# A change to a kernel

A Trainium2 kernel in raw Bass. Each change is traced through the code before it is run; then its result is given, and at the end why.

## The inputs

From the reference program:

~~~python
kernel_name = 'mk_gnn_resnorm_d2_gnn_r8_ac1039'
_drawn_inputs = setup_inputs
def setup_inputs(seed: int=0):
    np.random.seed(seed)
    _w = jnp.asarray
    def _rec_inputs():
        import jax
        import jax.numpy as jnp
        _gk = jax.random.key(seed)
        x = -0.0009044 + 1 * jax.random.normal(jax.random.fold_in(_gk, 1), (12500, 32), jnp.float32)
        src = jax.random.randint(jax.random.fold_in(_gk, 2), (400000,), 0, 12500, jnp.int32)
        dst = jax.random.randint(jax.random.fold_in(_gk, 3), (400000,), 0, 12500, jnp.int32)
        _o = jnp.argsort(dst, stable=True)
        src = src[_o]
        dst = dst[_o]
        edge_attr_32 = -9.77346e-05 + 0.999888 * jax.random.normal(jax.random.fold_in(_gk, 12), (400000, 32), jnp.float32)
        return (x, src, dst, edge_attr_32)
    x, src, dst, edge_attr_32 = _rec_inputs()
    def _L0_gnn_setup():
        import jax, jax.numpy as jnp
        import numpy as np
        N_NODES = 6250
        N_EDGES = 200000
        D_FEAT = 32
        key = jax.random.key(seed)
        k1, k2, k3, k4 = jax.random.split(key, 4)
        node_feat = jax.random.normal(k1, (N_NODES, D_FEAT), dtype=jnp.float32)
        edge_feat = jax.random.normal(k2, (N_EDGES, D_FEAT), dtype=jnp.float32)
        eps = jnp.zeros((1,), dtype=jnp.float32)
        src = jax.random.randint(k3, (N_EDGES,), 0, N_NODES, dtype=jnp.int64)
        dst = jax.random.randint(k4, (N_EDGES,), 0, N_NODES, dtype=jnp.int64)
        return {'node_feat': node_feat, 'edge_feat': edge_feat, 'eps': eps, 'src': src, 'dst': dst}
    _L0_gnn_all = _L0_gnn_setup()
    _L0_gnn_in = {k: v for k, v in _L0_gnn_all.items() if k in ('eps',)}
    del _L0_gnn_all
    def _L1_gnn_setup():
        import jax, jax.numpy as jnp
        import numpy as np
        N_NODES = 12500
        key = jax.random.key(seed)
        k1, k2, k3 = jax.random.split(key, 3)
        node_f = jax.random.normal(k1, (N_NODES, 32), dtype=jnp.float32)
        src = jax.random.randint(k2, (200000,), 0, N_NODES, dtype=jnp.int64)
        dst = jax.random.randint(k3, (200000,), 0, N_NODES, dtype=jnp.int64)
        return {'node_f': node_f, 'src': src, 'dst': dst}
    _L1_gnn_all = _L1_gnn_setup()
    _L1_gnn_in = {k: v for k, v in _L1_gnn_all.items() if k in ()}
    del _L1_gnn_all
    return {'x': x, 'src': src, 'dst': dst, 'edge_attr_32': edge_attr_32, 'L0_gnn_eps': _L0_gnn_in['eps']}
def setup_inputs(seed=0):
    import zlib
    import numpy as np
    out = dict(_drawn_inputs(seed))
    spreads = {}
    factors = {}
    for name, (base, spread) in spreads.items():
        noise = np.random.default_rng([zlib.crc32(name.encode()), seed]).standard_normal(out[name].shape)
        drawn = base * np.exp(spread * noise) if base else spread * noise
        out[name] = jnp.asarray(drawn.astype(out[name].dtype))
    for name, factor in factors.items():
        out[name] = (out[name] * factor).astype(out[name].dtype)
    return out
~~~

## The kernel

This version passes the check below. Parts that the changes do not touch are left out, as marked.

~~~python
import concourse.bass as bass
from concourse import mybir
from contextlib import ExitStack
F32, BF16, F16, I32, U32 = mybir.dt.float32, mybir.dt.bfloat16, mybir.dt.float16, mybir.dt.int32, mybir.dt.uint32
ALU = mybir.AluOpType
ACT = mybir.ActivationFunctionType
AX = mybir.AxisListType
P = 128
PARTS = 3
SPAN = 7
LN_EPS = 1e-5
ROUND = 12582912.0
def build(nc, x, src, dst, edge, eps, out, table, x1):
    N, D = x.shape
    E = src.shape[0]
    J = 25
    GE = P * J
    G = E // GE
    W = P
    C = -(-N // P)
    DE = D + 1
    D3 = PARTS * D
# ... lines 23 to 37 stand in the diff
            return (lambda name, shape, dt=F32: stack.enter_context(nc.sbuf_tensor(name, shape, dt)),
                    lambda name: stack.enter_context(nc.psum_tensor(name, [P, 512], F32)))
        sb, pb = allocators(ctx)
        def sem(name):
            return ctx.enter_context(nc.semaphore(name))
        iota_i = sb("iota_i", [P, P], I32)
        iota = sb("iota", [P, P])
        iota_b = sb("iota_b", [P, P], BF16)
# ... lines 46 to 50 left out
        fold = sb("fold", [D3, D])
        ones = sb("ones", [P, 1])
# ... lines 53 to 56 left out
        acc = sb("acc", [D3, P * C + W])
        r_out = sb("r_out", [P, C])
        r_in = sb("r_in", [P, C])
        x_parts = sb("x_parts", [P, C, D3], BF16)
        hi_all = sb("hi_all", [P, J, NC])
        key_all = sb("key_all", [P, J, NC])
# ... lines 63 to 69 stand in the diff
        s_const = sem("s_const")
        s_x = sem("s_x")
        s_prep = sem("s_prep")
        s_in = [sem(f"s_in{k}") for k in range(2)]
        s_rows = [sem(f"s_rows{k}") for k in range(2)]
        s_late = sem("s_late")
        s_mark = sem("s_mark")
        s_v = sem("s_v")
        s_a = sem("s_a")
# ... lines 79 to 85 left out
            def __call__(self, ins):
                ins.then_inc(self.s, 1)
                self.n += 1
                return self.n
        V, A, PE, GP = Tally(s_v), Tally(s_a), Tally(s_pe), Tally(s_gp)
        def last_dim(ap, n):
# ... lines 92 to 112 stand in the diff
        keys_i = hi_all[:, :, :].rearrange("p j g -> p (j g)")[:, 0:KEYS].bitcast(I32)
        with nc.Block() as block:
            @block.gpsimd
            def _(gp):
                gp.iota(iota_i[:, :], [[1, P]], base=0, channel_multiplier=0).then_inc(s_const, 1)
                gp.iota(col_i[:, :], [[0, 1]], base=0, channel_multiplier=1).then_inc(s_const, 1)
                gp.iota(keys_i, [[1, KEYS]], base=0, channel_multiplier=0).then_inc(s_const, 1)
            @block.vector
            def _(ve):
                V(ve.memset(zero_bf[:, :], 0.0))
                V(ve.memset(ones[:, :], 1.0))
# ... lines 124 to 127 left out
                V(ve.tensor_copy(iota_b[:, :], iota_i[:, :]))
                V(ve.tensor_copy(col[:, :], col_i[:, :]))
                for q, m in enumerate((D, SPAN)):
                    n = V(ve.tensor_scalar(high[:, q:q + 1], col_i[:, :], 0.5 - m / 2, 1.0 / m, ALU.add, ALU.mult))
                ve.wait_ge(s_v, n)
                n = V(ve.tensor_scalar(high[:, :], high[:, :], ROUND, ROUND, ALU.add, ALU.subtract))
                V(ve.tensor_scalar(ident[:, :], iota[:, :], col[:, 0:1], None, ALU.is_equal))
                ve.wait_ge(s_v, n)
                for q, m in enumerate((D, SPAN)):
                    n = V(ve.scalar_tensor_tensor(low[:, q:q + 1], high[:, q:q + 1], -float(m), col[:, :], ALU.mult, ALU.add))
                ve.wait_ge(s_v, n)
# ... lines 139 to 150 stand in the diff
                dst_t = sb("dst_t", [P, 2, J], I32)
                base_t = sb("base_t", [P, 2, 1], I32)
                edge_t = sb("edge_t", [P, 2, J, D])
                rows = sb("rows", [P, 2, J, D])
                msg = sb("msg", [P, J, DE])
                rel = sb("rel", [P, J])
                quot = sb("quot", [P, J])
                s_hi = sb("s_hi", [P, J])
                s_lo = sb("s_lo", [P, J])
                dst_hot = sb("dst_hot", [P, J, W])
                hi_hot = sb("hi_hot", [P, J, P], BF16)
                lo_hot = sb("lo_hot", [P, J, C], BF16)
                c_dst = sb("c_dst", [NC, J, P], I32)
                c_src = sb("c_src", [NC, J, P], I32)
                c_rel = sb("c_rel", [NC, J, P])
                c_hi = sb("c_hi", [NC, J, P])
                c_key = c_src[:, :, :].bitcast(F32)
                first = sb("first", [J, NC])
# ... lines 169 to 173 left out
                agg = pb("agg")[0:DE, 0:W]
                turn = [pb(f"turn{k}") for k in range(2)]
                misc = pb("misc")
                iota_ps = pb("iota_ps")[:, 0:P]
                edge_ps = own.enter_context(nc.psum_tensor("edge_ps", [P, 1024], F32))[:, 0:J * D].rearrange("p (j d) -> p j d", d=D)
                s_edge = sem("s_edge")
                VG = 10
                PIECES = [(0, J - CH), (J - CH, J)]
                TB = 512 // NC
                ROUNDS = [(what, t, min(TB, J - t)) for what in range(2) for t in range(0, J, TB)]
                def prepare_dve(ve):
                    def after(ins):
                        ve.wait_ge(s_v, V(ins))
# ... lines 187 to 190 left out
                    ve.wait_ge(s_prep, 64)
# ... lines 192 to 211 left out
                    V(ve.tensor_scalar(lost1[:, :], misc[0:1, 2 * NC:2 * NC + 1], 0.0, None, ALU.is_gt))
                    return n_keys, n_pick, n_bad
                def prepare_pe(te):
                    te.wait_ge(s_v, n_keys)
                    for k, (what, t, m) in enumerate(ROUNDS):
                        if k >= 2:
                            te.wait_ge(s_a, k - 1)
                        for q in range(m):
                            turned = (c_hi[:, :, :], c_key)[what][:, t + q, :]
                            last = te.transpose(turn[k % 2][:, q * NC:(q + 1) * NC], turned, ident[0:NC, 0:NC])
                        PE(last)
                    te.wait_ge(s_v, n_bad)
                    for h in range(2):
                        te.matmul(misc[0:HS[h], h * NC:(h + 1) * NC], pick[:, h, 0:HS[h]], first[:, :], start=True, stop=True)
                    PE(te.matmul(misc[0:1, 2 * NC:2 * NC + 1], bad[:, :], ones[0:NC, :], start=True, stop=True))
                with nc.Block() as block:
                    @block.vector
                    def _(ve):
# ... lines 230 to 280 stand in the diff
                            sp.dma_start(x_0[p0:p1, :, :].rearrange("p c d -> p (c d)"),
# ... lines 282 to 305 stand in the diff
                        for k, (what, t, m) in enumerate(ROUNDS):
# ... lines 307 to 338 stand in the diff
            LAST = max(NC + 1, NG)
            pairs = min(NC, NG) // 2 - 1
            def each(engine, step, last):
                step(0, 0, 0)
                step(1, 1, 0)
                with engine.Fori(0, pairs) as i:
                    for slot in range(2):
                        step(i * 2 + (2 + slot), slot, i + 1)
                for k in range(2 + 2 * pairs, last + 1):
                    step(k, k % 2, k // 2)
            def within(k, lo, hi):
                return not isinstance(k, int) or lo <= k <= hi
            with ExitStack() as own:
                sb, pb = allocators(own)
                src_t = sb("src_1", [P, 2, JG], I32)
                dst_t = sb("dst_1", [P, 2, JG], I32)
                base_t = sb("base_1", [P, 2, 1], I32)
                rows = sb("rows_1", [P, 2, JG, D3], BF16)
                rel = sb("rel_1", [P, JG])
                dst_hot = sb("dst_hot_1", [P, JG, W], BF16)
                reach = sb("reach", [P, 2, NG])
                ends = sb("ends", [P, 2])
                outside = sb("outside", [P, 1])
                hi_g = sb("hi_g", [P, 2, J])
                key_g = sb("key_g", [P, 2, J])
                hi_hot = sb("hi_hot_1", [P, 2, CH, P], BF16)
# ... lines 365 to 367 left out
                slots = sb("slots", [max(HS), 2, D])
                place_hot = sb("place_hot", [max(HS), 2, W])
                built = [own.enter_context(nc.psum_tensor(f"built{k}", [P, 2, 512], F32)) for k in range(3)]
                applied = pb("applied")[0:D3, 0:J * SPAN]
                shared = pb("shared")
                agg = shared[0:D3, 0:W]
                small = shared[:, W:512]
                slot_ps = small[0:max(HS), 0:2 * D]
                put = small[0:D, 2 * D:2 * D + W]
                l_in = [sem(f"l_in{k}") for k in range(2)]
                l_rows = [sem(f"l_rows{k}") for k in range(2)]
                l_hot = sem("l_hot")
                l_rel = sem("l_rel")
# ... lines 381 to 384 left out
                l_moved = sem("l_moved")
# ... lines 386 to 391 left out
                l_reach = sem("l_reach")
                l_prod = sem("l_prod")
                RING = [t % 3 for t in range(J - 1)] + [1]
# ... lines 395 to 397 left out
                    return (counts[:, slot, :, t * SPAN:(t + 1) * SPAN].rearrange("p (h c) d -> p h c d", h=2),
                            built[RING[t]][:, :, 0:HK].rearrange("p h (c d) -> p h c d", d=SPAN))
                with nc.Block() as block:
                    @block.sync
                    def _(sp):
                        def step(g, slot, use):
# ... lines 404 to 410 stand in the diff
                        def step(g, slot, use):
                            gp.wait_ge(l_in[slot], (use + 1) * 48)
                            gp.sem_inc(s_mark, 1)
# ... lines 414 to 420 stand in the diff
                        ve.sem_inc(l_moved, 1)
                        def step(k, slot, use):
                            hot = within(k, 0, NG - 1)
                            adding = within(k, 1, NG)
                            building = within(k, 0, NC - 1)
# ... lines 426 to 433 stand in the diff
                                r = (slot + q) % 2
                                if not (isinstance(k, int) and k * J + q * CH < 2 * CH):
                                    ve.wait_ge(l_built, k * J + (q * CH - CH))
                                ve.tensor_tensor(hi_hot[:, r, :, :], tiles_of(iota_b[:, :], CH), last_dim(hi_g[:, slot, q * CH:(q + 1) * CH], P), ALU.is_equal)
                                for t in range(CH):
                                    last = ve.tensor_scalar(key_hot[:, r, t, :], key_iota, key_g[:, slot, q * CH + t:q * CH + t + 1], None, ALU.is_equal)
                                last.then_inc(l_chunk, 1)
                            if building:
                                ve.tensor_copy(hi_g[:, slot, :], hi_all[:, :, bass.ds(k, 1)].squeeze(2)).then_inc(l_keys, 1)
                                ve.tensor_copy(key_g[:, slot, :], key_all[:, :, bass.ds(k, 1)].squeeze(2)).then_inc(l_keys, 1)
                                ve.wait_ge(l_keys, k * 2 + 2)
                            chunk(0)
                            if hot:
# ... lines 447 to 453 stand in the diff
                                ve.wait_ge(l_sum, k)
                                if within(k, 2, NG):
                                    ve.wait_ge(l_moved, k - 1)
                                window = acc[:, bass.ds(base, W)]
# ... lines 458 to 465 stand in the diff
                            if placing:
                                for h in range(2):
                                    ve.tensor_scalar(place_hot[0:HS[h], h, :], iota[0:HS[h], :], place[0:HS[h], h, bass.ds(k - 2, 1)], None, ALU.is_equal)
                                ve.wait_ge(l_slot, k - 1)
                                for h in range(2):
                                    last = ve.tensor_copy(slots[0:HS[h], h, :], slot_ps[0:HS[h], h * D:(h + 1) * D])
                                last.then_inc(l_place, 1)
                            chunk(3)
                            if hot:
                                dst_hots(HJ, JG).then_inc(l_hot, 1)
                            chunk(4)
                            if placing:
                                first = ve.value_load(first_i[0:1, bass.ds(k - 2, 1)], min_val=0, max_val=N - 1)
                                ve.wait_ge(l_put, k - 1)
                                ve.wait_ge(l_added, k if within(k, 2, NG) else NG)
                                window = acc[0:D, bass.ds(first, W)]
# ... lines 482 to 491 stand in the diff
                    def _(sc):
                        def step(k, slot, use):
                            if within(k, 0, NC - 1):
                                for t in range(J):
                                    if t == 0 and within(k, 2, NC - 1):
                                        sc.wait_ge(l_applied, k - 1)
                                    sc.wait_ge(l_built, k * J + (t + 1))
                                    sc.activation(*counts_of(slot, t), ACT.Copy).then_inc(l_counts, 1)
                            if within(k, 1, NC):
                                sc.wait_ge(l_applied, k)
                                if within(k, 2, NC):
                                    sc.wait_ge(l_slot, k - 1)
                                sc.activation(prod[:, :], applied[:, :], ACT.Copy).then_inc(l_prod, 1)
                        each(sc, step, LAST)
                    @block.tensor
                    def _(te):
                        def step(k, slot, use):
                            other = 1 - slot
                            other_use = use + slot
                            gathered = within(k, 1, NG)
                            building = within(k, 0, NC - 1)
                            applying = within(k, 1, NC)
                            placing = within(k, 2, NC + 1)
                            for t in range(J):
                                if building:
# ... lines 517 to 519 left out
                                    if not (isinstance(k, int) and k * J + t < since(t)):
                                        te.wait_ge(l_counts, k * J + (t + 1 - since(t)))
                                    for h in range(2):
                                        last = te.matmul(built[RING[t]][:, h, 0:HK], hi_hot[:, r, t % CH, :],
                                                         key_hot[:, r, t % CH, h * HK:(h + 1) * HK], start=True, stop=True)
                                    last.then_inc(l_built, 1)
                                if gathered and t == 0:
                                    te.wait_ge(l_rows[other], other_use * (16 * JG))
                                    te.wait_ge(l_hot, k)
                                    if within(k, 2, NG):
# ... lines 530 to 536 stand in the diff
                                        te.wait_ge(l_counts, k * J)
                                        if within(k, 2, NC):
                                            te.wait_ge(l_prod, k - 1)
                                    for c in range(C * (t - 1) // (J - 1), C * t // (J - 1)):
                                        last = te.matmul(applied[:, :], x_parts[:, c, :], counts[:, other, c, :], start=(c == 0), stop=(c == C - 1))
                                    if t == J - 1:
                                        last.then_inc(l_applied, 1)
                                if placing and t == 7:
                                    te.wait_ge(l_prod, k - 1)
                                    te.wait_ge(l_added, k if gathered else NG)
                                    te.wait_ge(l_moved, k - 1)
                                    for h in range(2):
                                        last = te.matmul(slot_ps[0:HS[h], h * D:(h + 1) * D], prod[:, h * HS[0]:h * HS[0] + HS[h]],
                                                         fold[:, :], start=True, stop=True)
                                    last.then_inc(l_slot, 1)
                                if placing and t == 18:
                                    te.wait_ge(l_place, k - 1)
                                    for h in range(2):
                                        last = te.matmul(put, slots[0:HS[h], h, :], place_hot[0:HS[h], h, :], start=(h == 0), stop=(h == 1))
# ... lines 556 to 562 stand in the diff
            assert groups * n * P == E
            src_t, dst_t, rows, rel, dst_hot, agg = buffers
            v0 = V.n
            g_in, g_rows, g_v, g_a, g_pe = (sem(f"g_{what}{layer}") for what in ("in", "rows", "v", "a", "pe"))
            B = 2 if layer == 0 else 1
            IN = 48 if layer == 0 else 32
            VT = B + 3 * C
            with nc.Block() as block:
                def when_lost(engine):
                    engine.wait_ge(s_v, v0)
                    said = engine.value_load(lost[D:DE, 0:1], min_val=0, max_val=1)
                    if layer == 1:
                        said = said + engine.value_load(lost1[:, :], min_val=0, max_val=1)
                    return engine.If(said > 0)
                @block.sync
                def _(sp):
# ... lines 579 to 594 stand in the diff
                        ve.memset(acc[:, :], 0.0).then_inc(g_v, 1)
                        with ve.Fori(0, groups) as g:
                            v = g * VT + 1
                            ve.wait_ge(g_in, (g + 1) * IN)
                            ve.tensor_copy(rel[:, 0:n], dst_t[:, 0, 0:n]).then_inc(g_v, 1)
                            if layer == 0:
                                ve.wait_ge(g_rows, (g + 1) * (16 * n))
                                ve.tensor_tensor(edge_t[:, 0, :, :], edge_t[:, 0, :, :], rows[:, 0, :, :], ALU.add).then_inc(g_v, 1)
                            with ve.Fori(0, C) as w:
                                u = v + B + w * 3
                                ve.wait_ge(g_v, u)
                                ve.tensor_tensor(dst_hot[:, 0:n, :], tiles_of(iota[:, :], n), last_dim(rel[:, 0:n], W), ALU.is_equal).then_inc(g_v, 1)
                                ve.wait_ge(g_v, u + 1)
                                ve.tensor_scalar(rel[:, 0:n], rel[:, 0:n], float(W), None, ALU.subtract).then_inc(g_v, 1)
                                ve.wait_ge(g_pe, g * C + w + 1)
                                window = acc[0:M, bass.ds(w * W, W)]
                                ve.tensor_tensor(window, window, agg[0:M, :], ALU.add).then_inc(g_v, 1)
                if layer == 0:
                    @block.scalar
                    def _(sc):
                        with when_lost(sc):
                            with sc.Fori(0, groups) as g:
                                sc.wait_ge(g_v, g * VT + 3)
                                sc.activation(msg[:, :, 0:D], edge_t[:, 0, :, :], ACT.Relu).then_inc(g_a, 1)
                @block.tensor
                def _(te):
                    with when_lost(te):
                        with te.Fori(0, groups) as g:
                            if layer == 0:
                                te.wait_ge(g_a, g + 1)
                            else:
                                te.wait_ge(g_rows, (g + 1) * (16 * n))
                            te.sem_inc(s_mark, 1)
                            with te.Fori(0, C) as w:
                                te.wait_ge(g_v, g * VT + w * 3 + (B + 2))
                                for j in range(n):
                                    lhs = msg[:, j, :] if layer == 0 else rows[:, 0, j, :]
                                    last = te.matmul(agg[0:M, :], lhs, dst_hot[:, j, :], start=(j == 0), stop=(j == n - 1))
                                last.then_inc(g_pe, 1)
# ... lines 634 to 655 left out
        def finish(layer, x_n):
            K, TC = (DE, 14) if layer == 0 else (D3, 5)
            rounds = [(c, min(TC, C - c)) for c in range(0, C, TC)]
            CUT = -(-len(rounds) // 2)
            with ExitStack() as own:
# ... lines 661 to 669 left out
                def add(engine, name, after, issue):
                    steps.append((engine, name, after, issue))
                def turned(te, k):
                    c0, n = rounds[k]
                    for t in range(n):
                        c = c0 + t
                        last = te.transpose(turn[k % 4][:, t * K:(t + 1) * K], acc[0:K, c:c + (P - 1) * C + 1:C], ident[0:K, 0:K])
# ... lines 677 to 693 left out
                for h, (c0, c1, last_round) in enumerate(parts):
# ... lines 695 to 701 left out
                    def step(engine, name, after, issue, h=h, q=q):
                        q.append((engine, f"{name} {'ab'[h]}", [f"{a} {'ab'[h]}" if isinstance(a, str) else f"{a[0]}" for a in after], issue))
# ... lines 704 to 721 left out
                    if layer == 0:
# ... lines 723 to 732 left out
                        step("sync", "table", [f"part {PARTS - 1}"], lambda sp, c0=c0, c1=c1: sp.dma_start(
                            table.rearrange("(p c) d -> p (c d)", c=C)[:, c0 * D3:c1 * D3], x_parts[:, c0:c1, :].rearrange("p c d -> p (c d)")).then_inc(s_out, 16))
                    step("vector", "output", ["rstd"], lambda ve, of=of, wide=wide: ve.tensor_tensor(of(x_n), of(y), wide(rstd), ALU.mult))
                    if layer == 0:
                        step("sync", "kept", ["output"], lambda sp, c0=c0, c1=c1: sp.dma_start(
                            x1.rearrange("(p c) d -> p (c d)", c=C)[:, c0 * D:c1 * D], x_n[:, c0:c1, :].rearrange("p c d -> p (c d)")).then_inc(s_out, 16))
                    else:
                        for n, (p0, p1) in enumerate(BANDS):
                            step("sync", f"stored {n}", ["output"] if n == 0 else [], lambda sp, c0=c0, c1=c1, p0=p0, p1=p1: sp.dma_start(
                                out[p0 * C:p1 * C, :].rearrange("(p c) d -> p (c d)", c=C)[:, c0 * D:c1 * D],
                                x_n[p0:p1, c0:c1, :].rearrange("p c d -> p (c d)")).then_inc(s_out, 16))
# ... lines 744 to 753 left out
                else:
                    add("sync", "x_n", [], lambda sp: sp.dma_start(x_n[:, :, :].rearrange("p c d -> p (c d)"), x1.rearrange("(p c) d -> p (c d)", c=C)).then_inc(s_x, 16))
# ... lines 756 to 772 left out
        hist = first_layer.enter_context(nc.psum_tensor("hist", [P, 512], F32))[:, 0:C]
# ... lines 774 to 794 left out
    table = nc.dram_tensor("table", (padded, PARTS * d), _mybir.dt.bfloat16, kind="Internal").ap()
# ... lines 796 to 799 left out
~~~

## The check

Each version is built for the chip and then run in the instruction-level simulator with its race detector on. The run must end, and the outputs must be finite and agree with the reference within bounds. A version can fail by a data race, a semaphore race, a deadlock, NaN or inf, wrong values, a read of memory that it has not written, or a refusal by the build. The simulator fills memory that was never written with NaN and refuses most reads of bytes that still belong to an earlier tile.

## Change 1, to the kernel above

~~~diff
--- before.py
+++ after.py
@@ -23,15 +23,18 @@
     TAIL = N - (P - 1) * C
     JG = 16
     BANDS = [(0, P - 16), (P - 16, P - 1)]
-    NG = 3 * J
-    NC = G - NG * JG // J
-    CE0 = NG * JG * P
+    M0, M1 = P - 1, P - 3
+    G0 = E // (M0 * J)
+    GE0, LAST0 = M0 * J, E - G0 * M0 * J
+    NG = 80
+    CE0 = NG * JG * M1
+    NC = (E - CE0) // GE
     KEYS = C * SPAN
     HK = KEYS // 2
     CH = 5
     HT = [13, J - 13]
     HS = [n * SPAN for n in HT]
-    assert G * GE == E and G % 2 == 1 and NC <= P and C % 2 == 0 and CE0 + NC * GE == E and CE0 % GE == 0
+    assert LAST0 == M1 * J and G0 % 2 == 1 and NC <= P and C % 2 == 0 and CE0 + NC * GE == E and CE0 % GE == 0
     assert 0 < TAIL <= C and HK <= 512 and max(HS) <= P and J % CH == 0 and J - 1 <= C and KEYS <= J * NC
     with ExitStack() as ctx:
         def allocators(stack):
@@ -63,7 +66,7 @@
         first_i = sb("first_i", [J, NC], I32)
         first_g = sb("first_g", [1, NG], I32)
         place = sb("place", [max(HS), 2, NC])
-        counted = sb("counted", [DE, G])
+        counted = sb("counted", [DE, G0 + 1])
         count = sb("count", [DE, 1])
         lost = sb("lost", [DE, 1], I32)
         lost1 = sb("lost1", [1, 1], I32)
@@ -92,21 +95,21 @@
             return ap.unsqueeze(2).to_broadcast([ap.shape[0], ap.shape[1], n])
         def tiles_of(ap, n):
             return ap.unsqueeze(1).to_broadcast([P, n, P])
-        def load_indices(sp, g, n, src_d, dst_d, base_d, s):
-            e0, ne = g * (n * P), n * P
-            sp.dma_start(src_d, src[bass.ds(e0, ne)].rearrange("(p j) -> p j", p=P)).then_inc(s, 16)
-            sp.dma_start(dst_d, dst[bass.ds(e0, ne)].rearrange("(p j) -> p j", p=P)).then_inc(s, 16)
+        def load_indices(sp, e0, m, n, src_d, dst_d, base_d, s):
+            ne = n * m
+            sp.dma_start(src_d[0:m, :], src[bass.ds(e0, ne)].rearrange("(p j) -> p j", p=m)).then_inc(s, 16)
+            sp.dma_start(dst_d[0:m, :], dst[bass.ds(e0, ne)].rearrange("(p j) -> p j", p=m)).then_inc(s, 16)
             if base_d is not None:
                 sp.dma_start(base_d, dst[bass.ds(e0, 1)].unsqueeze(0).to_broadcast([P, 1])).then_inc(s, 16)
-        def load_edges(sp, g, edge_d, s):
-            e0 = g * GE
-            sp.dma_start(edge_d.rearrange("p j d -> p (j d)"),
-                         edge[bass.ds(e0, GE), :].rearrange("(p j) d -> p (j d)", p=P)).then_inc(s, 16)
-        def gathers(gp, j0, j1, nodes, rows_d, src_d, s):
+        def load_edges(sp, e0, bands, edge_d, s):
+            for p0, p1 in bands:
+                sp.dma_start(edge_d[p0:p1, :, :].rearrange("p j d -> p (j d)"),
+                             edge[bass.ds(e0 + p0 * J, (p1 - p0) * J), :].rearrange("(p j) d -> p (j d)", p=p1 - p0)).then_inc(s, 16)
+        def gathers(gp, m, j0, j1, nodes, rows_d, src_d, s):
             for j in range(j0, j1):
                 gp.indirect_dma_start(
-                    rows_d[:, j, :], None, nodes,
-                    bass.IndirectOffsetOnAxis(ap=src_d[:, j:j + 1].bitcast(U32), axis=0),
+                    rows_d[0:m, j, :], None, nodes,
+                    bass.IndirectOffsetOnAxis(ap=src_d[0:m, j:j + 1].bitcast(U32), axis=0),
                 ).then_inc(s, 16)
         first_layer = ctx.enter_context(ExitStack())
         x_0 = first_layer.enter_context(nc.sbuf_tensor("x_0", [P, C, D], F32))
@@ -139,12 +142,13 @@
                 V(ve.tensor_scalar(fold[:, :], iota[0:D3, 0:D], low[0:D3, 0:1], None, ALU.is_equal))
         n_const = V.n
         def layer_0():
-            turns = G // 2
+            turns = (G0 - 1) // 2
             def both(engine, step):
                 with engine.Fori(0, turns) as i:
                     for slot in range(2):
-                        step(i, slot, i * 2 + slot)
-                step(turns, 0, G - 1)
+                        step(i, slot, i * 2 + slot, M0)
+                step(turns, 0, G0 - 1, M0)
+                step(turns, 1, G0, M1)
             with ExitStack() as own:
                 sb, pb = allocators(own)
                 src_t = sb("src_t", [P, 2, J], I32)
@@ -230,51 +234,51 @@
                         nonlocal n_keys, n_bad, v0
                         n_keys, _, n_bad = prepare_dve(ve)
                         v0 = V.n
-                        def step(i, slot, g):
+                        def step(i, slot, g, m):
                             v = g * VG + v0
-                            is_last = isinstance(g, int)
-                            ve.wait_ge(s_in[slot], (i + 1) * 64)
-                            ve.tensor_scalar(rel[:, :], dst_t[:, slot, :], base_t[:, slot, 0:1], None, ALU.subtract).then_inc(s_v, 1)
+                            src_g, dst_g = src_t[0:m, slot, :], dst_t[0:m, slot, :]
+                            row = iota_ps[0:m, :].unsqueeze(1).to_broadcast([m, J, P])
+                            ve.wait_ge(s_in[slot], (i + 1) * 80)
+                            ve.tensor_scalar(rel[0:m, :], dst_g, base_t[0:m, slot, 0:1], None, ALU.subtract).then_inc(s_v, 1)
                             base = ve.value_load(dst_t[0:1, slot, 0:1], min_val=0, max_val=N - 1)
-                            ve.tensor_scalar(quot[:, :], src_t[:, slot, :], 0.5 - C / 2, 1.0 / C, ALU.add, ALU.mult).then_inc(s_v, 1)
+                            ve.tensor_scalar(quot[0:m, :], src_g, 0.5 - C / 2, 1.0 / C, ALU.add, ALU.mult).then_inc(s_v, 1)
                             ve.wait_ge(s_v, v + 2)
-                            ve.tensor_scalar(s_hi[:, :], quot[:, :], ROUND, ROUND, ALU.add, ALU.subtract).then_inc(s_v, 1)
+                            ve.tensor_scalar(s_hi[0:m, :], quot[0:m, :], ROUND, ROUND, ALU.add, ALU.subtract).then_inc(s_v, 1)
                             ve.wait_ge(s_v, v + 3)
-                            ve.scalar_tensor_tensor(s_lo[:, :], s_hi[:, :], -float(C), src_t[:, slot, :], ALU.mult, ALU.add).then_inc(s_v, 1)
-                            ve.tensor_tensor(hi_hot[:, :, :], tiles_of(iota_ps, J), last_dim(s_hi[:, :], P), ALU.is_equal).then_inc(s_v, 1)
+                            ve.scalar_tensor_tensor(s_lo[0:m, :], s_hi[0:m, :], -float(C), src_g, ALU.mult, ALU.add).then_inc(s_v, 1)
+                            ve.tensor_tensor(hi_hot[0:m, :, :], row, last_dim(s_hi[0:m, :], P), ALU.is_equal).then_inc(s_v, 1)
                             ve.wait_ge(s_v, v + 4)
-                            ve.tensor_tensor(lo_hot[:, :, :], tiles_of(iota_ps, J)[:, :, 0:C], last_dim(s_lo[:, :], C), ALU.is_equal).then_inc(s_v, 1)
-                            ve.tensor_tensor(dst_hot[:, :, :], tiles_of(iota_ps, J), last_dim(rel[:, :], W), ALU.is_equal).then_inc(s_v, 1)
-                            for j0, j1 in PIECES if is_last else [(0, J)]:
+                            ve.tensor_tensor(lo_hot[0:m, :, :], row[:, :, 0:C], last_dim(s_lo[0:m, :], C), ALU.is_equal).then_inc(s_v, 1)
+                            ve.tensor_tensor(dst_hot[0:m, :, :], row, last_dim(rel[0:m, :], W), ALU.is_equal).then_inc(s_v, 1)
+                            for j0, j1 in PIECES if m == M1 else [(0, J)]:
                                 if j0 == 0:
                                     ve.wait_ge(s_rows[slot], i * (16 * J) + 16 * j1)
+                                    ve.wait_ge(s_edge, g + 1)
                                 else:
                                     ve.wait_ge(s_late, 16 * (j1 - j0))
-                                if j0 == 0:
-                                    ve.wait_ge(s_edge, g + 1)
-                                ve.tensor_tensor(edge_t[:, slot, j0:j1, :], edge_ps[:, j0:j1, :], rows[:, slot, j0:j1, :], ALU.add).then_inc(s_v, 1)
+                                ve.tensor_tensor(edge_t[0:m, slot, j0:j1, :], edge_ps[0:m, j0:j1, :], rows[0:m, slot, j0:j1, :], ALU.add).then_inc(s_v, 1)
                             ve.wait_ge(s_agg, g + 1)
                             window = acc[0:DE, bass.ds(base, W)]
                             ve.tensor_tensor(window, window, agg[:, :], ALU.add).then_inc(s_v, 1)
                             ve.tensor_reduce(counted[D:DE, bass.ds(g, 1)], agg[D:DE, :], AX.X, ALU.add).then_inc(s_v, 1)
                         both(ve, step)
-                        V.n += VG * G + len(PIECES) - 1
+                        V.n += VG * (G0 + 1) + len(PIECES) - 1
                         ve.wait_ge(s_v, V.n)
                         n = V(ve.tensor_reduce(count[D:DE, :], counted[D:DE, :], AX.X, ALU.add))
                         ve.wait_ge(s_v, n)
                         V(ve.tensor_scalar(lost[D:DE, :], count[D:DE, :], float(E), None, ALU.not_equal))
                     @block.sync
                     def _(sp):
-                        def load(g, slot):
-                            load_indices(sp, g, J, src_t[:, slot, :], dst_t[:, slot, :], base_t[:, slot, :], s_in[slot])
-                            load_edges(sp, g, edge_t[:, slot, :, :], s_in[slot])
+                        def load(g, slot, m):
+                            load_indices(sp, g * GE0, m, J, src_t[:, slot, :], dst_t[:, slot, :], base_t[:, slot, :], s_in[slot])
+                            load_edges(sp, g * GE0, [(0, P - 16), (P - 16, m)], edge_t[:, slot, :, :], s_in[slot])
                         for slot in range(2):
-                            load(slot, slot)
+                            load(slot, slot, M0)
                         sp.dma_start(c_dst[:, :, :].rearrange("g j p -> g (j p)"), dst[CE0:E].rearrange("(g e) -> g e", e=GE)).then_inc(s_prep, 16)
                         sp.dma_start(c_src[:, :, :].rearrange("g j p -> g (j p)"), src[CE0:E].rearrange("(g e) -> g e", e=GE)).then_inc(s_prep, 16)
                         with nc.allow_non_contiguous_dma(reason="one index of each tile, once"):
                             sp.dma_start(first_i[:, :], dst[CE0:E].rearrange("(g j p) -> j g p", p=P, j=J)[:, :, 0]).then_inc(s_prep, 16)
-                            sp.dma_start(first_g[:, :], dst[0:CE0].rearrange("(a g e) -> a g e", a=1, e=JG * P)[:, :, 0]).then_inc(s_prep, 16)
+                            sp.dma_start(first_g[:, :], dst[0:CE0].rearrange("(a g e) -> a g e", a=1, e=JG * M1)[:, :, 0]).then_inc(s_prep, 16)
                         sp.dma_start(eps_t[:, :], eps.unsqueeze(0).to_broadcast([P, 1])).then_inc(s_x, 16)
                         sp.wait_ge(s_v, n_const + 1)
                         for p0, p1 in BANDS:
@@ -282,24 +286,25 @@
                                          x[p0 * C:p1 * C, :].rearrange("(p c) d -> p (c d)", c=C)).then_inc(s_x, 16)
                         sp.dma_start(x_0[P - 1:P, 0:TAIL, :].rearrange("p c d -> p (c d)"),
                                      x[(P - 1) * C:N, :].rearrange("(p c) d -> p (c d)", p=1)).then_inc(s_x, 16)
-                        def refill(i, slot, g):
+                        def refill(i, slot, g, m):
                             sp.wait_ge(s_a, g + (len(ROUNDS) + 1))
-                            load(g + 2, slot)
+                            load(g + 2, slot, m)
                         with sp.Fori(0, turns - 1) as i:
                             for slot in range(2):
-                                refill(i, slot, i * 2 + slot)
-                        refill(turns - 1, 0, G - 3)
+                                refill(i, slot, i * 2 + slot, M0)
+                        refill(turns - 1, 0, G0 - 3, M0)
+                        refill(turns - 1, 1, G0 - 2, M1)
                     @block.gpsimd
                     def _(gp):
                         for h in range(2):
                             gp.iota(pick_i[:, h, :], [[1, max(HT)], [0, SPAN]], base=h * HT[0], channel_multiplier=0).then_inc(s_const, 1)
-                        def step(i, slot, g):
-                            gp.wait_ge(s_in[slot], (i + 1) * 64)
+                        def step(i, slot, g, m):
+                            gp.wait_ge(s_in[slot], (i + 1) * 80)
                             gp.sem_inc(s_mark, 1)
-                            n = PIECES[0][1] if isinstance(g, int) else J
-                            gathers(gp, 0, n, x[:, :], rows[:, slot, :, :], src_t[:, slot, :], s_rows[slot])
+                            n = PIECES[0][1] if m == M1 else J
+                            gathers(gp, m, 0, n, x[:, :], rows[:, slot, :, :], src_t[:, slot, :], s_rows[slot])
                             if n < J:
-                                gathers(gp, n, J, x[:, :], rows[:, slot, :, :], src_t[:, slot, :], s_late)
+                                gathers(gp, m, n, J, x[:, :], rows[:, slot, :, :], src_t[:, slot, :], s_late)
                         both(gp, step)
                     @block.scalar
                     def _(sc):
@@ -307,32 +312,30 @@
                             sc.wait_ge(s_pe, k + 1)
                             A(sc.activation((hi_all, key_all)[what][:, t:t + m, :],
                                             turn[k % 2][:, 0:m * NC].rearrange("p (t g) -> p t g", g=NC), ACT.Copy))
-                        def hold_edges(i, slot):
-                            sc.wait_ge(s_in[slot], (i + 1) * 64)
-                            sc.activation(edge_ps, edge_t[:, slot, :, :], ACT.Copy).then_inc(s_edge, 1)
-                        def step(i, slot, g):
-                            hold_edges(i, slot)
-                            for n, (j0, j1) in enumerate(PIECES if isinstance(g, int) else [(0, J)]):
+                        def step(i, slot, g, m):
+                            sc.wait_ge(s_in[slot], (i + 1) * 80)
+                            sc.activation(edge_ps[0:m, :, :], edge_t[0:m, slot, :, :], ACT.Copy).then_inc(s_edge, 1)
+                            for n, (j0, j1) in enumerate(PIECES if m == M1 else [(0, J)]):
                                 sc.wait_ge(s_v, g * VG + (v0 + 8 + n))
-                                sc.activation(msg[:, j0:j1, 0:D], edge_t[:, slot, j0:j1, :], ACT.Relu).then_inc(s_a, 1)
+                                sc.activation(msg[0:m, j0:j1, 0:D], edge_t[0:m, slot, j0:j1, :], ACT.Relu).then_inc(s_a, 1)
                         both(sc, step)
                     @block.tensor
                     def _(te):
                         te.wait_ge(s_v, n_const)
                         te.matmul(hist[:, :], zero_bf[:, :], zero_bf[:, 0:C], start=True, stop=False)
                         prepare_pe(te)
-                        def step(i, slot, g):
+                        def step(i, slot, g, m):
                             te.wait_ge(s_v, g * VG + (v0 + 6))
                             for j in range(J):
-                                te.matmul(hist[:, :], hi_hot[:, j, :], lo_hot[:, j, :], start=False, stop=False)
-                            for n, (j0, j1) in enumerate(PIECES if isinstance(g, int) else [(0, J)]):
+                                te.matmul(hist[:, :], hi_hot[0:m, j, :], lo_hot[0:m, j, :], start=False, stop=False)
+                            for n, (j0, j1) in enumerate(PIECES if m == M1 else [(0, J)]):
                                 te.wait_ge(s_a, g + (len(ROUNDS) + 1 + n))
                                 for j in range(j0, j1):
-                                    last = te.matmul(agg[:, :], msg[:, j, :], dst_hot[:, j, :], start=(j == 0), stop=(j == J - 1))
+                                    last = te.matmul(agg[:, :], msg[0:m, j, :], dst_hot[0:m, j, :], start=(j == 0), stop=(j == J - 1))
                             last.then_inc(s_agg, 1)
                         both(te, step)
                         PE(te.matmul(hist[:, :], zero_bf[:, :], zero_bf[:, 0:C], start=False, stop=True))
-                A.n += G + len(PIECES) - 1
+                A.n += G0 + len(PIECES)
                 general_sums(0, x[:, :], J, DE, (src_t, dst_t, rows, rel, dst_hot, agg), edge_t, msg)
         n_keys = n_bad = v0 = 0
         def layer_1():
@@ -404,7 +407,7 @@
                             if within(g, 2, NG):
                                 sp.wait_ge(l_rows[slot], use * (16 * JG))
                                 sp.wait_ge(l_hot, g - 1)
-                            load_indices(sp, g, JG, src_t[:, slot, :], dst_t[:, slot, :], base_t[:, slot, :], l_in[slot])
+                            load_indices(sp, g * (JG * M1), M1, JG, src_t[:, slot, :], dst_t[:, slot, :], base_t[:, slot, :], l_in[slot])
                         each(sp, step, NG - 1)
                     @block.gpsimd
                     def _(gp):
@@ -414,7 +417,7 @@
                             if within(g, 2, NG):
                                 gp.wait_ge(l_sum, g - 1)
                                 gp.sem_inc(s_mark, 1)
-                            gathers(gp, 0, JG, table[:, :], rows[:, slot, :, :], src_t[:, slot, :], l_rows[slot])
+                            gathers(gp, M1, 0, JG, table[:, :], rows[:, slot, :, :], src_t[:, slot, :], l_rows[slot])
                         each(gp, step, NG - 1)
                     @block.vector
                     def _(ve):
@@ -426,8 +429,8 @@
                             placing = within(k, 2, NC + 1)
                             HJ = JG // 2
                             def dst_hots(j0, j1):
-                                return ve.tensor_tensor(dst_hot[:, j0:j1, :], tiles_of(iota_b[:, :], j1 - j0),
-                                                        last_dim(rel[:, j0:j1], W), ALU.is_equal)
+                                return ve.tensor_tensor(dst_hot[0:M1, j0:j1, :], tiles_of(iota_b[:, :], j1 - j0)[0:M1, :, :],
+                                                        last_dim(rel[0:M1, j0:j1], W), ALU.is_equal)
                             def chunk(q):
                                 if not building:
                                     return
@@ -447,7 +450,7 @@
                                 if within(k, 1, NG - 1):
                                     ve.wait_ge(l_hot, k)
                                 ve.wait_ge(l_in[slot], (use + 1) * 48)
-                                ve.tensor_scalar(rel[:, :], dst_t[:, slot, :], base_t[:, slot, 0:1], None, ALU.subtract).then_inc(l_rel, 1)
+                                ve.tensor_scalar(rel[0:M1, :], dst_t[0:M1, slot, :], base_t[0:M1, slot, 0:1], None, ALU.subtract).then_inc(l_rel, 1)
                             chunk(1)
                             if adding:
                                 base = ve.value_load(first_g[0:1, bass.ds(k - 1, 1)], min_val=0, max_val=N - 1)
@@ -458,8 +461,8 @@
                                 ve.tensor_tensor(window, window, agg[:, :], ALU.add).then_inc(l_added, 1)
                             if hot:
                                 ve.wait_ge(l_rel, k + 1)
-                                ve.tensor_reduce(reach[:, 0:1, bass.ds(k, 1)].squeeze(2), rel[:, :], AX.X, ALU.max).then_inc(l_reach, 1)
-                                ve.tensor_reduce(reach[:, 1:2, bass.ds(k, 1)].squeeze(2), rel[:, :], AX.X, ALU.min).then_inc(l_reach, 1)
+                                ve.tensor_reduce(reach[0:M1, 0:1, bass.ds(k, 1)].squeeze(2), rel[0:M1, :], AX.X, ALU.max).then_inc(l_reach, 1)
+                                ve.tensor_reduce(reach[0:M1, 1:2, bass.ds(k, 1)].squeeze(2), rel[0:M1, :], AX.X, ALU.min).then_inc(l_reach, 1)
                             if hot:
                                 dst_hots(0, HJ)
                             chunk(2)
@@ -482,10 +485,10 @@
                                 ve.tensor_tensor(window, window, put, ALU.add).then_inc(l_moved, 1)
                         each(ve, step, LAST)
                         ve.wait_ge(l_reach, 2 * NG)
-                        V(ve.tensor_reduce(ends[:, 0:1], reach[:, 0, :], AX.X, ALU.max))
-                        ve.wait_ge(s_v, V(ve.tensor_reduce(ends[:, 1:2], reach[:, 1, :], AX.X, ALU.min)))
-                        ve.wait_ge(s_v, V(ve.tensor_scalar(outside[:, :], ends[:, 0:1], float(W - 1), None, ALU.is_gt)))
-                        V(ve.scalar_tensor_tensor(outside[:, :], ends[:, 1:2], 0.0, outside[:, :], ALU.is_lt, ALU.add))
+                        V(ve.tensor_reduce(ends[0:M1, 0:1], reach[0:M1, 0, :], AX.X, ALU.max))
+                        ve.wait_ge(s_v, V(ve.tensor_reduce(ends[0:M1, 1:2], reach[0:M1, 1, :], AX.X, ALU.min)))
+                        ve.wait_ge(s_v, V(ve.tensor_scalar(outside[0:M1, :], ends[0:M1, 0:1], float(W - 1), None, ALU.is_gt)))
+                        V(ve.scalar_tensor_tensor(outside[0:M1, :], ends[0:M1, 1:2], 0.0, outside[0:M1, :], ALU.is_lt, ALU.add))
                         ve.wait_ge(s_pe, PE.n + 1)
                         V(ve.scalar_tensor_tensor(lost1[:, :], small[0:1, 0:1], 0.0, lost1[:, :], ALU.is_gt, ALU.max))
                     @block.scalar
@@ -530,7 +533,7 @@
                                         te.wait_ge(l_added, k - 1)
                                         te.wait_ge(l_moved, k - 1)
                                     for j in range(JG):
-                                        last = te.matmul(agg[:, :], rows[:, other, j, :], dst_hot[:, j, :], start=(j == 0), stop=(j == JG - 1))
+                                        last = te.matmul(agg[:, :], rows[0:M1, other, j, :], dst_hot[0:M1, j, :], start=(j == 0), stop=(j == JG - 1))
                                     last.then_inc(l_sum, 1)
                                 if applying and t > 0:
                                     if t == 1:
@@ -556,7 +559,7 @@
                                     last.then_inc(l_put, 1)
                         each(te, step, LAST)
                         te.wait_ge(s_v, V.n - 1)
-                        PE(te.matmul(small[0:1, 0:1], outside[:, :], ones[:, :], start=True, stop=True))
+                        PE(te.matmul(small[0:1, 0:1], outside[0:M1, :], ones[0:M1, :], start=True, stop=True))
                 general_sums(1, table[:, :], CH, D3, (src_t, dst_t, rows, rel, dst_hot, agg), None, None)
         def general_sums(layer, nodes, n, M, buffers, edge_t, msg):
             groups = E // (n * P)
@@ -579,16 +582,16 @@
                     with when_lost(sp):
                         with sp.Fori(0, groups) as g:
                             sp.wait_ge(g_v, g * VT + 1)
-                            load_indices(sp, g, n, src_t[:, 0, 0:n], dst_t[:, 0, 0:n], None, g_in)
+                            load_indices(sp, g * (n * P), P, n, src_t[:, 0, 0:n], dst_t[:, 0, 0:n], None, g_in)
                             if layer == 0:
-                                load_edges(sp, g, edge_t[:, 0, :, :], g_in)
+                                load_edges(sp, g * GE, [(0, P)], edge_t[:, 0, :, :], g_in)
                 @block.gpsimd
                 def _(gp):
                     with when_lost(gp):
                         with gp.Fori(0, groups) as g:
                             gp.wait_ge(g_in, (g + 1) * IN)
                             gp.sem_inc(s_mark, 1)
-                            gathers(gp, 0, n, nodes, rows[:, 0, :, :], src_t[:, 0, :], g_rows)
+                            gathers(gp, P, 0, n, nodes, rows[:, 0, :, :], src_t[:, 0, :], g_rows)
                 @block.vector
                 def _(ve):
                     with when_lost(ve):
~~~

### Trace

1. Hunks in order.
 - Constants: adds M0=127, M1=125, G0, GE0 and LAST0. NG goes from `3 * J`=75 to 80. CE0, NC and the assert are redefined.
 - `counted` becomes `[DE, G0 + 1]`.
 - `load_indices`, `load_edges` and `gathers` take an edge offset, a partition count m, and bands.
 - Layer 0 `both`: one more step, slot 1, with m=M1.
 - Layer 0 vector: slices `[0:m]`, `s_in` threshold 64 to 80, PIECES chosen by `m == M1`, `V.n` count.
 - Layer 0 sync: loads in two bands, `first_g` stride, refills.
 - Layer 0 gpsimd, scalar and tensor: the same slicing, `A.n` count.
 - Layer 1: `load_indices`, `gathers`, `dst_hots`, `rel`, `reach`, `ends`, `outside` and the sum matmuls are cut to `[0:M1]`.
 - `general_sums`: the callers pass P and explicit offsets.

2. Constants. E=400000, J=25 and GE=3200. M0*J=3175, G0=125 and 125*3175=396875, so LAST0=3125=125*25 and the assert holds; G0 is odd. CE0=80*16*125=160000=50*3200. NC=240000/3200=75. Before the change, NC was 125-48=77 and NG was 75. C=98 and KEYS=686, at most 25*75. All asserts hold. The order of the two counts has flipped: before, NG=75 < NC=77; now NG=80 > NC=75. That is kept for the steps on layer 1.

3. Layer 0 loop. `turns`=62, so g runs 0..123 in the loop, then `step(62, 0, 124, M0)` and `step(62, 1, 125, M1)`: 126 steps, and `counted` has 126 columns, each written once. Loads: 0 and 1 first; the loop over 61 trips loads 2..123; `refill(61, 0, 122, M0)` loads 124 and `refill(61, 1, 123, M1)` loads 125. The last load starts at 396875 and takes 3125 edges, ending at 400000. In bounds.

4. Do the increments of `s_in` match 80? src, dst, base and two edge bands (0..112 and 112..m) give 5*16=80 per use. The `general_sums` IN of 48 has src, dst and one band. Both match.

5. Semaphore arithmetic of layer 0. Each vector step increments `s_v` ten times (rel, quot, s_hi, s_lo, hi_hot, lo_hot, dst_hot, edge sum, window, counted); the last has eleven. `V.n += VG * (G0 + 1) + 1` gives 1261, which agrees. Scalar: 125 single activations plus two pieces is 127 = `G0 + len(PIECES)`. `s_rows[1]` in the last step: 62*400+320, while the gathers of columns 20..24 go to `s_late`, 80. ROUNDS: TB=512//75=6, five rounds for each of two, ten as before. All agree.

6. Could a refill overwrite a buffer still read? `sp.wait_ge(s_a, g + (len(ROUNDS) + 1))` is met after the Relu of step g, which waited for the edge sum at v+8; by then the src, dst, rows and edge readers of that slot are finished. `edge_ps` is rewritten only after that Relu, hence after its vector reader. The gathers wait for the new `s_in`. Closed.

7. Are rows 127 (or 125..127) read unwritten? Vector, scalar and tensor all slice `[0:m]`: msg, hi_hot, lo_hot, dst_hot, rel, edge_t, rows. The matmuls contract over m partitions starting at 0, and write `agg` and `hist` whole. Each vector operation has at most one PSUM tensor input, as the Trainium skill's PSUM page requires. The line that sets column D of msg is left out; its buffer is unchanged.

8. Layer 1 slices. Tiles take 2000 edges; `first_g` takes `dst` at stride 16*125=2000, the base of each such tile. `rel`, `dst_hot`, `rows`, `reach`, `ends` and `outside` are written and read over 0..124 only, and the final matmul uses `ones[0:M1, :]`. Consistent.

9. Layer 1 schedule. LAST=max(76, 80)=80 and pairs=75//2-1=36. `each` runs 0, 1, the loop over k=2..73, then k=74..80 unrolled. Ranges: hot 0..79; adding and gathered 1..80; building 0..74; applying 1..75; placing 2..76. In the loop every `within` returns true, which is right for 2..73. So steps 77..80 have sums but no placing. Before, placing ran to 78 while sums ended at 75, so this tail is new.

10. Does a wait in the sums count something that placing produces? Vector: `if within(k, 2, NG): ve.wait_ge(l_moved, k - 1)`. Tensor, before the sum matmuls and under the same condition: `te.wait_ge(l_moved, k - 1)`. The increments of `l_moved` are `ve.sem_inc(l_moved, 1)` once before the steps, and `ve.tensor_tensor(window, window, put, ALU.add).then_inc(l_moved, 1)` once per placing step.

11. Values by hand. k=2: `l_moved` is 1, the wait wants 1. Middle, k=40: placings 2..39 give 38, plus 1 is 39, wanted 39. k=76: placings 2..75 give 75, wanted 75; this step then places for the last time, making 76. k=77: wanted 76, met. k=78: wanted 77, but placings number 75 in all and the total stays at 76. `within(78, 2, 80)` is true, so the wait is issued.

12. Could anything else raise it? The other `l_moved` lines are waits in the vector and tensor steps, and the diff's numbering joins the placing block to `each(ve, step, LAST)` with no gap. The left-out tensor lines 517 to 519 sit under `if building:`, false at k=78. Tensor stops at `te.wait_ge(l_moved, k - 1)` in step 78, so `l_sum` stays at 77. Vector at step 78 stops at `ve.wait_ge(l_sum, k)`, wanting 78. Neither can move; gpsimd then stalls on `l_sum`.

13. Other waits of the tail: placing at k=75 and 76 uses `l_added` k, reached by sums of those steps. `l_built` and `l_counts` waits are limited to building and applying ranges. No second fault there.

14. Weighing. Layer 0 counts and slices agree, and no build refusal shows in the printed lines. The stuck wait at layer 1 step 78 does not depend on the schedule: the threshold 77 exceeds the largest value 76. The forecast is a hang there.

Verdict before the run: it deadlocks (chance of passing: 3 in 100).

### Result

The version deadlocked.

~~~text
DeadlockException: Deadlock detected!
simulate(): machine quiescent with 37 timeline(s) still parked — deadlock:
  core 0 I-2227: parked on SemWait { wait: SyncWait { sync_type: semaphore, id: 132, ant_name: Some("l_sum"), wait_mode: sem_ge_imm, wait_value: Some(78), wait_reg: None }, receive_overhead_ns: 8 }
  core 0 I-2864: parked on SemWait { wait: SyncWait { sync_type: semaphore, id: 132, ant_name: Some("l_sum"), wait_mode: sem_ge_imm, wait_value: Some(78), wait_reg: None }, receive_overhead_ns: 11 }
  core 0 I-4539: parked on SemWait { wait: SyncWait { sync_type: semaphore, id: 131, ant_name: Some("l_moved"), wait_mode: sem_ge_imm, wait_value: Some(77), wait_reg: None }, receive_overhead_ns: 29 }
~~~

## Trying a fix

Steps 11 and 12 found it: the third line's `l_moved` wait for 77 exceeds the 76 increments ever made, and both `l_sum` waits for 78 follow. Vector repeats that wait. Both sums need it only through k=NC+2=77, which already waits for the last placing.

~~~diff
--- before.py
+++ after.py
@@ -456,5 +456,5 @@
                                 base = ve.value_load(first_g[0:1, bass.ds(k - 1, 1)], min_val=0, max_val=N - 1)
                                 ve.wait_ge(l_sum, k)
-                                if within(k, 2, NG):
+                                if within(k, 2, NC + 2):
                                     ve.wait_ge(l_moved, k - 1)
                                 window = acc[:, bass.ds(base, W)]
@@ -532,5 +532,6 @@
                                     if within(k, 2, NG):
                                         te.wait_ge(l_added, k - 1)
-                                        te.wait_ge(l_moved, k - 1)
+                                        if within(k, 2, NC + 2):
+                                            te.wait_ge(l_moved, k - 1)
                                     for j in range(JG):
                                         last = te.matmul(agg[:, :], rows[0:M1, other, j, :], dst_hot[0:M1, j, :], start=(j == 0), stop=(j == JG - 1))
~~~

At k=77 both engines wait for 76, the final count, so every placing is ordered before steps 78 to 80, which still wait on `l_added` or `l_sum`. The loop steps keep their waits, because `within` is true there. No increment changes. The remaining risk is a second fault in the 80-tile tail, or in the left-out preparation with NC=75, that the hang concealed; the printed counts show none. Chance of passing: 87 in 100.

The patched version passed the check.

The run confirms that the kernel finishes with all 80 sums and agrees with the reference; the patched version was not run on a chip. The patch cures the fault: each engine drops only its waits for steps 78 to 80, whose counts cannot be reached and whose order the wait of step 77 already gives. No tile, part of the change or overlap is given up. Neither hunk was tested alone.

## Why change 1 failed

A wait can end only if its threshold is at most the total its increments reach. That total, here one before the steps plus one per placing, follows from `within(k, 2, NC + 1)`, while the threshold followed NG through `within(k, 2, NG)`. Before the change NG=75 and NC=77: the largest of these waits was 74, with placing running to k=78. That order of the two counts protected the same lines.

By the code's arithmetic a chip would hang too (not run): the Trainium skill's page Debugging Trainium Hangs names an unsatisfiable semaphore wait as a cause.

The trace in hindsight. The trace's forecast was right, for the right cause. Steps 9 to 12 decided it: step 9 set the ends of sums and placing side by side, step 11 compared the threshold with the total, and step 12 looked for any other increment. The patched version's pass settles, for the checker, the doubts closed in steps 3 to 8 on slices, loads and counts, and the tail checked in step 13. It need not settle the IN of 48 in step 4: the loops of `general_sums` run only under `engine.If(said > 0)`, and no printed message says whether they did. Step 7 leaned on a left-out line for column D of msg, step 12 on diff numbering and left-out tensor lines; neither carried the arithmetic. Step 11 has a slip at k=76: it says "placings 2..75 give 75", but they are 74, and the first `ve.sem_inc(l_moved, 1)` makes 75; the totals it compares are right.

To carry over. When a change to loop constants makes one of two interleaved streams outlast the other, compare every wait threshold written in the step index with the total its increments can reach, at the last steps of the longer stream.
